# A change to a kernel

A Trainium2 kernel in raw Bass. Each change is traced through the code before it is run; then its result is given, and at the end why.

## The inputs

From the reference program:

~~~python
kernel_name = 'mk_xattn_ffn_d2_seqx_r2_54a787'
~~~

The reference program's inputs, by name, type and shape:

~~~text
x: float32 [2, 2048, 512]
ctx_1024: float32 [2, 128, 512]
itok_BxS_0_511: int32 [2, 2048]
L0_xattn_Wq: float32 [512, 512]
L0_xattn_Wkv: float32 [1024, 512]
L0_xattn_Wo: float32 [512, 512]
L0_ffn_rhs: float32 [512, 512]
L1_xattn_in_proj_weight: float32 [1536, 512]
L1_xattn_in_proj_bias: float32 [1536]
L1_xattn_out_w: float32 [512, 512]
L1_xattn_out_b: float32 [512]
L1_ffn_w_switch: float32 [512, 8]
L1_ffn_b_switch: float32 [8]
L1_ffn_w1: float32 [8, 512, 2048]
L1_ffn_b1: float32 [8, 2048]
L1_ffn_w2: float32 [8, 2048, 512]
L1_ffn_b2: float32 [8, 512]
~~~

## The kernel

This version passes the check below. Parts that the changes do not touch are left out, as marked.

~~~python
import numpy as np
import concourse.bass as bass
from concourse import mybir
from contextlib import ExitStack
P = 128
B, S, D = 2, 2048, 512
T = B * S
KEYS = 128
H, HD = 16, 32
KC = D // P
HPC = H // KC
SUP = 512
NSUB = SUP // P
NSUP = T // SUP
NSUP_B = NSUP // B
NT = T // P
E, F = 8, 2048
CAP = T // 2 // E
RT = CAP // P
NU, UF = 4, F // 4
UC = UF // P
# ... lines 22 to 29 left out
X_BANK = (0, 1, 0, 1)
NS = 2 * NSUP
RING = 6
def build(nc, x, ctxT, segT, seg, wq0, wkv0, wo0, rhs, wqkv1, bq1, bk1, bv1, wo1, bo1,
# ... lines 34 to 39 left out
    inv_dram = nc.dram_tensor("inv_scratch", [2, HPC, KC * SUP], fp32, kind="Internal").ap()
    x_tiles = x.rearrange("(n p) d -> n p d", p=P)
    x2_tiles = x2_dram.rearrange("(n p) d -> n p d", p=P)
    out_tiles = out.rearrange("(n p) d -> n p d", p=P)
    slot_tiles = slots_dram.rearrange("(n p) d -> n p d", p=P)
    ctx = ExitStack()
    with ctx:
# ... lines 47 to 50 left out
        def sb(name, shape, dt):
            return attn.enter_context(nc.sbuf_tensor(name, shape, dt))
        def sem(name):
            return ctx.enter_context(nc.semaphore(name))
        ident = keep("ident", [P, P], fp32)
# ... lines 56 to 66 stand in the diff
        c_raw = sb("c_raw", [P, RING, SUP], fp32)
        inv = sb("inv", [P, SUP], fp32)
        wo_hi, wo_lo = sb("wo_hi", [P, KC, D], f32r), sb("wo_lo", [P, KC, D], f32r)
        cT_hi = sb("cT_hi", [P, KC, SUP], f32r)
        with nc.sbuf_tensor("c_full", [P, KC, SUP], fp32) as c_full:
            pass
        cT_lo = sb("cT_lo", [P, KC, SUP], f32r)
        xb = sb("xb", [P, NSUB, D], fp32)
        xs0 = sb("xs0", [P, NSUB, ROW], fp32)
        xs1 = sb("xs1", [P, NSUB, ROW], fp32)
        xn = sb("xn", [P, NSUB, D], fp32)
# ... lines 78 to 101 left out
        t_shift = sb("t_shift", [P, NSUB], fp32)
# ... lines 103 to 110 left out
        wsw_sb = sb("wsw_sb", [P, KC, HD], fp32)
        bsw_sb = sb("bsw_sb", [P, 1], fp32)
        pick = sb("pick", [P, E], fp32)
        logits, expl = sb("logits", [P, NSUB, E], fp32), sb("expl", [P, NSUB, E], fp32)
        top8, top_at = sb("top8", [P, NSUB, 8], fp32), sb("top_at", [P, NSUB, 8], u32)
        route, psum_e, pmax, scale_t = (sb("route", [P, NSUB], fp32), sb("psum_e", [P, NSUB], fp32),
                                        sb("pmax", [P, NSUB], fp32), sb("scale_t", [P, NSUB], fp32))
        lane8 = sb("lane8", [P, E], fp32)
        onehot = sb("onehot", [P, NSUB, E], bf16)
        upto, onesb = sb("upto", [P, P], bf16), sb("onesb", [P, P], bf16)
        carry, place = sb("carry", [P, E], fp32), sb("place", [P, NSUB, E], fp32)
        pos, full = sb("pos", [P, NSUB], fp32), sb("full", [P, NSUB], fp32)
        slot_f, slot = sb("slot_f", [P, NSUB], fp32), sb("slot", [P, NSUB], u32)
        token_num = sb("token_num", [P, NT], i32)
        logP = q_sets[:, :, :].rearrange("p a b -> p (a b)").bitcast(fp32)
# ... lines 126 to 128 left out
        wk_stage = (probs[:, :, :], xn[:, :, :])
        wv_stage = (c_raw[:, 0:KC, :], xs0[:, :, 0:D])
        ctxT_sb = xb[:, 0:2, :].rearrange("p a (c n) -> p (a c) n", c=2)
        def flat(a):
# ... lines 133 to 138 stand in the diff
        moe = ExitStack()
        ctx.enter_context(moe)
        def mb(name, shape, dt):
            return moe.enter_context(nc.sbuf_tensor(name, shape, dt))
        NR = NU
# ... lines 144 to 156 left out
        e_var_eps = mb("e_var_eps", [P, RT], fp32)
        e_rstd = mb("e_rstd", [P, RT], fp32)
# ... lines 159 to 166 stand in the diff
                ("ctx", "wk0", "wv0", "wk1", "wv1", "wq0", "wo0", "wq1", "wo1", "rhs", "small", "bv", "bo")}
# ... lines 168 to 176 left out
        xb_load = [sem(f"xb_load{j}") for j in range(NSUB)]
# ... lines 178 to 182 left out
        q_done, q_hi_done, q_lo_done = sem("q_done"), sem("q_hi_done"), sem("q_lo_done")
        r_done, max_done, m_done, aux_done = sem("r_done"), sem("max_done"), sem("m_done"), sem("aux_done")
        st_done, exp_done = sem("st_done"), sem("exp_done")
        pv_done, craw_done, sum_done = sem("pv_done"), sem("craw_done"), sem("sum_done")
        inv_done, inv_store, invb_load = sem("inv_done"), sem("inv_store"), sem("invb_load")
        c_mul, c_hi_done, c_lo_done = sem("c_mul"), sem("c_hi_done"), sem("c_lo_done")
        o_done, res_done, xb_biased = sem("o_done"), sem("res_done"), sem("xb_biased")
# ... lines 190 to 194 left out
        rt_done, rt_evac, r_log, r_log_evac, r_lt, r_lt_evac = (
            sem("rt_done"), sem("rt_evac"), sem("r_log"), sem("r_log_evac"), sem("r_lt"), sem("r_lt_evac"))
# ... lines 197 to 203 stand in the diff
        tokn_load, tok_load, b2_load = sem("tokn_load"), sem("tok_load"), sem("b2_load")
# ... lines 205 to 208 left out
        e_y, e_yb, e_yout, e_id, y_store = sem("e_y"), sem("e_yb"), sem("e_yout"), sem("e_id"), sem("y_store")
# ... lines 210 to 216 stand in the diff
        def batch(s):
            return s % NSUP // NSUP_B
        def ahead(e, u, steps, more):
            if u + steps < NU:
                return e, u + steps
            return (e + 1, u + steps - NU) if more else None
        def mm3(out, a_hi, a_lo, b_hi, b_lo, start, stop):
            nc.tensor.matmul(out, a_hi, b_hi, start=start, stop=False)
            nc.tensor.matmul(out, a_hi, b_lo, start=False, stop=False)
            return nc.tensor.matmul(out, a_lo, b_hi, start=False, stop=stop)
        def wait(e, s, v):
            if not isinstance(v, int) or v > 0:
                e.wait_ge(s, v)
# ... lines 230 to 232 left out
        def cols128(n):
            return slice(n * P, (n + 1) * P)
        def head(g):
            return slice(HD * g, HD * (g + 1))
        def real(s):
            return 0 <= s < NS
        block = ctx.enter_context(nc.Block())
        @block.sync
        def _(sp):
            def load(dst, src, s):
                sp.dma_start(dst, src).then_inc(s, 16)
            def chunked(w):
                return w.rearrange("(k p) n -> p k n", p=P)
            def load_x(s, j, dst, sems):
                if layer(s) == 1:
                    sp.wait_ge(x2_store[j], 16 * (s - NSUP + 1))
                load(dst[:, j, :], (x_tiles, x2_tiles)[layer(s)][NSUB * (s % NSUP) + j, :, :], sems[j])
# ... lines 250 to 275 left out
            def w1_load(e, u):
                load(w1_raw[:, u, :, :], w1_u[e, u, :, :, :], w_load[0][u])
            def w2_load(e, u):
                load(w2_raw[:, u, :, :], w2_u[e, u, :, :, :], w_load[1][u])
            def unit_loads(e, u):
                wait(sp, w_lo_done[0], NU * (e - 1) + u + 1)
                w1_load(e, u)
                wait(sp, w_lo_done[1], NU * (e - 1) + u + 1)
                w2_load(e, u)
            def expert(e, more, units=True):
                for u in range(NU):
                    if units:
                        unit_loads(e, u)
# ... lines 289 to 295 stand in the diff
                        sp.wait_ge(xT_done, NSUB * (X - 1) + j + 1)
                        load_x(X, j, xa, xa_load)
                if 0 < X < NSUP:
                    sp.wait_ge(seg_clamped, X)
                    load_seg(X)
                if i == -1:
                    sp.wait_ge(wq_done, 1)
# ... lines 303 to 313 left out
                if i == 3:
                    sp.wait_ge(rhs_done, KC)
                    load(w_stage, chunked(wqkv1[:, 0:D]), ld_w["wq1"])
                if i == 7:
                    sp.wait_ge(wq_done, 2)
# ... lines 319 to 340 stand in the diff
                        if layer(TT) == 0:
# ... lines 342 to 356 stand in the diff
                expert(e, True)
            expert(E - 1, False)
        @block.gpsimd
        def _(pool):
# ... lines 361 to 401 left out
            def tail_root(s, h):
                inverse_root(t_var_eps[:, 2 * h:2 * h + 2], t_mean_var[:, 2 * h:2 * h + 2, 1],
                             t_rstd[:, 2 * h:2 * h + 2], t_aggr, NSUB * s + 2 * h + 2,
                             t_var, 2 * s + h + 1, t_rstd_done)
# ... lines 406 to 452 left out
            def bias_xb(s, j):
                pool.wait_ge(xb_load[j], 16 * (s + 1))
                if s == NSUP and j == 0:
                    pool.wait_ge(ld_w["bo"], 16)
                g_.tensor_tensor(xb[:, j, :], xb[:, j, :], bo_sb, ALU.add).then_inc(xb_biased, 1)
            def scatter_rows(s):
                wait_apart(pool, r_slot, s - NSUP + 1)
                if s == NSUP:
                    pool.wait_ge(slot_zero, 16 * E * RT)
                for j in range(NSUB):
# ... lines 463 to 469 stand in the diff
                if i == -2:
                    sets(0)
                    continue
                if real(O) and layer(O) == 1:
# ... lines 474 to 490 left out
                if i == 1:
                    pool.wait_ge(rhs_amax, 1)
                    pool.wait_ge(v_evac, 2 * B)
                    g_.partition_all_reduce(rscale[:, :], xn[:, 0, :], P,
                                            bass.bass_isa.ReduceOp.absmax).then_inc(rhs_all, 1)
                if real(O):
                    tail_root(O, 0)
                if 0 <= X < NSUP and X > 0:
# ... lines 499 to 504 stand in the diff
            def scatter(e):
                for r in range(RT):
                    wait_apart(pool, e_yout, RT * e + r + 1)
                    pool.indirect_dma_start(
                        out, bass.IndirectOffsetOnAxis(ap=tok_id[:, r:r + 1], axis=0),
# ... lines 510 to 515 stand in the diff
            scatter(E - 1)
            pool.wait_ge(y_store, 16 * E * RT)
        @block.scalar
        def _(act):
# ... lines 520 to 535 left out
            def exps(s, m):
                for g in range(HPC):
                    act.wait_ge(st_done, HPC * (KC * s + m) + g + 1)
                    if g == 0:
                        wait(act, sum_done, KC * s + m)
                    a.activation(probs[:, g, :], st_bank[g][:, :], ACT.Exp).then_inc(exp_done, 1)
            def q_high(s, m):
                act.wait_ge(q_done, KC * s + m + 1)
                wait(act, st_done, HPC * (KC * (s - 1) + m + 1))
                if layer(s) == 0:
                    a.activation(qT_hi[:, m, :], q_bank[:, :], ACT.Copy).then_inc(q_hi_done, 1)
                else:
                    a.activation(qT_hi[:, m, :], q_bank[:, :], ACT.Identity,
                                 bias=bq_sb[:, m:m + 1]).then_inc(q_hi_done, 1)
# ... lines 550 to 563 stand in the diff
                a.activation(xa[:, j, :], xa[:, j, :], ACT.Identity, bias=shift[:, j:j + 1],
                             scale=rstd[:, j:j + 1]).then_inc(xn_done, 1)
            def x_high(s, j):
                act.wait_ge(xT_done, NSUB * s + j + 1)
                wait(act, q_done, KC * s)
                a.activation(xT_hi[:, :, cols128(j)],
                             st_bank[X_BANK[j]][:, :].rearrange("p (k t) -> p k t", k=KC),
                             ACT.Copy).then_inc(xT_hi_done, 1)
            def aux_copy(s):
                act.wait_ge(m_done, s + 1)
                wait(act, st_done, HPC * KC * s)
                a.activation(aux[:, :], st_bank[3][:, :], ACT.Copy).then_inc(aux_done, 1)
            def tail_norm(s, j):
# ... lines 577 to 587 stand in the diff
                for j in (2 * h, 2 * h + 1):
                    a.activation(xn[:, j, :], xn[:, j, :], ACT.Identity, bias=magic[:, 0:1],
                                 scale=linv[:, j:j + 1]).then_inc(f_q, 1)
                wait(act, f_T, 2 * s + h)
                for j in (2 * h, 2 * h + 1):
                    act.wait_ge(f_q, NSUB * s + j + 1)
                    a.activation(zb[:, j % 2, :], xn[:, j, :], ACT.Identity, bias=magic[:, 1:2]).then_inc(f_z, 1)
            def z_copy(s, h):
                act.wait_ge(f_T, 2 * s + h + 1)
                wait(act, f_acc, NSUB * s + 2 * h)
                a.activation(zT[:, :, :, :].rearrange("p a k t -> p (a k t)"), o_bank[:, :].bitcast(bf16),
                             ACT.Copy).then_inc(f_T_evac, 1)
            def route_copy(s, j):
                act.wait_ge(rt_done, NSUB * (s - NSUP) + j + 1)
# ... lines 602 to 614 stand in the diff
            def wq_high(L):
                act.wait_ge(ld_w[f"wq{L}"], 16)
                wait(act, q_done, KC * NSUP * L)
                a.activation(wq_hi[:, :, :], w_stage, ACT.Copy, scale=SCALE).then_inc(wq_hi_done, 1)
            def wo_high(L):
                act.wait_ge(ld_w[f"wo{L}"], 16)
                wait(act, o_done, NT * L)
                a.activation(wo_hi[:, :, :], w_stage, ACT.Copy).then_inc(wo_hi_done, 1)
# ... lines 623 to 625 left out
            act.wait_ge(bias_scaled, 1)
# ... lines 627 to 633 stand in the diff
                if i > -2:
# ... lines 635 to 703 left out
                if mid:
                    c_copy(i, 3)
                if fr:
                    aux_copy(F)
                if i == NSUP - 2:
# ... lines 709 to 714 stand in the diff
                a.activation(w1_hi[:, u % 2, :, :], w1_raw[:, u, :, :], ACT.Copy).then_inc(w_hi_done[0], 1)
            def w2_high(e, u):
                act.wait_ge(w_load[1][u], 16 * (e + 1))
                wait(act, e_y, NU * e + u - 1)
                a.activation(w2_hi[:, u % 2, :, :], w2_raw[:, u, :, :], ACT.Copy).then_inc(w_hi_done[1], 1)
            def hidden(e, u):
                c = NU * e + u
                wait(act, e_hlo, c - 1)
                for f in range(UC):
                    if f % 2 == 0:
                        act.wait_ge(e_h, RT * c + f // 2 + 1)
                    a.activation(hid[:, u % 2, f, :], hT_bank[u % 2][f // 2][:, CAP * (f % 2):CAP * (f % 2 + 1)], ACT.Relu,
                                 bias=b1_sb[:, bass.ds(c * UC + f, 1)]).then_inc(e_relu, 1)
# ... lines 728 to 730 left out
            def rows_high(e):
                wait(act, e_h, RT * NU * e)
                for r in range(RT):
                    act.wait_ge(e_T, RT * e + r + 1)
                    a.activation(tT_hi[:, :, cols128(r)], tt_bank[r][:, :].rearrange("p (k t) -> p k t", k=KC),
                                 ACT.Copy).then_inc(e_T_hi, 1)
            act.wait_ge(sum_done, KC * NS)
# ... lines 738 to 743 stand in the diff
            w1_high(0, 1)
# ... lines 745 to 762 left out
        def _(dve):
# ... lines 764 to 881 left out
            def inverse(s, h):
                half = slice(SUP // 2 * h, SUP // 2 * (h + 1))
                if h == 0:
                    dve.wait_ge(sum_done, KC * (s + 1))
                    wait(dve, inv_store, 16 * s)
                v.reciprocal(inv[:, half], sum_bank[:, half]).then_inc(inv_done, 1)
            def c_scale(s, m):
                n = KC * s + m
# ... lines 890 to 900 stand in the diff
                if layer(s) == 0:
                    dve.wait_ge(xb_load[j], 16 * (s + 1))
                    wait(dve, x2_store[j], 16 * s)
                    if s == 0:
                        dve.wait_ge(v_done, 2 * B)
                else:
                    dve.wait_ge(xb_biased, NSUB * (s - NSUP) + j + 1)
# ... lines 908 to 914 stand in the diff
                    v.bn_stats(t_moments[:, j, :], xs_of(s)[:, j, 0:D]).then_inc(t_stats, 1)
                for j in (2 * h, 2 * h + 1):
                    wait_apart(dve, t_stats, NSUB * s + j + 1)
                    v.bn_aggr(t_mean_var[:, j, :], t_moments[:, j, :]).then_inc(t_aggr, 1)
            def tail_shift(s, h):
                two = slice(2 * h, 2 * h + 2)
                dve.wait_ge(t_rstd_done, 2 * s + h + 1)
                v.scalar_tensor_tensor(t_shift[:, two], t_mean_var[:, two, 0], -1.0, t_rstd[:, two],
                                       ALU.mult, ALU.mult).then_inc(t_shift_done, 1)
# ... lines 924 to 940 left out
            def link(ins):
                count[0] += 1
                ins.then_inc(r_step, 1)
                dve.wait_ge(r_step, count[0])
            def mark(ins):
                count[0] += 1
                ins.then_inc(r_step, 1)
# ... lines 948 to 954 stand in the diff
                    mark(v.max(top8[:, j, :], logits[:, j, :]))
                dve.wait_ge(r_step, count[0])
                v.tensor_tensor(expl[:, :, :], logits[:, :, :],
                                top8[:, :, 0:1].to_broadcast([P, NSUB, E]), ALU.subtract).then_inc(r_negtop, 1)
                for j in range(NSUB):
                    mark(v.max_index(top_at[:, j, :], top8[:, j, :], logits[:, j, :]))
                dve.wait_ge(r_step, count[0])
                link(v.tensor_copy(route[:, :], top_at[:, :, 0]))
                v.tensor_tensor(onehot[:, :, :], lane8[:, :].unsqueeze(1).to_broadcast([P, NSUB, E]),
                                route[:, :].unsqueeze(2).to_broadcast([P, NSUB, E]), ALU.is_equal)\
                    .then_inc(r_hot, 1)
            def place_tokens(s):
                n = s - NSUP
                dve.wait_ge(r_exp, n + 1)
                link(v.tensor_reduce(psum_e[:, :], expl[:, :, :], AX.X, ALU.add))
                link(v.reciprocal(pmax[:, :], psum_e[:, :]))
# ... lines 971 to 979 stand in the diff
                mark(v.tensor_scalar(full[:, :], pos[:, :], CAP + 0.5, float(NOWHERE), ALU.is_gt, ALU.mult))
                link(v.scalar_tensor_tensor(slot_f[:, :], route[:, :], float(CAP), pos[:, :], ALU.mult, ALU.add))
                link(v.tensor_tensor(slot_f[:, :], slot_f[:, :], full[:, :], ALU.add))
                mark(v.tensor_copy(xs_of(s)[:, :, D + 1], scale_t[:, :]))
                mark(v.tensor_copy(xs_of(s)[:, :, D].bitcast(i32), token_num[:, NSUB * n:NSUB * (n + 1)]))
                wait(dve, slot_store, 16 * NSUB * n)
# ... lines 986 to 992 stand in the diff
            v.tensor_copy(identb[:, :], ident[:, :]).then_inc(dve_consts, 1)
# ... lines 994 to 997 left out
            dve.wait_ge(ld_w["small"], 16 * len(SMALL))
# ... lines 999 to 1005 stand in the diff
                if i > -2:
                    if oo:
                        inverse(O, 0)
# ... lines 1009 to 1096 left out
                if i > -2 and oo:
                    tail_stat(O, 1)
                if i == NSUP - 2:
# ... lines 1100 to 1105 stand in the diff
                                ALU.subtract).then_inc(w_lo_done[0], 1)
            def w2_low(e, u):
                dve.wait_ge(w_hi_done[1], NU * e + u + 1)
# ... lines 1109 to 1130 left out
            def results(e):
# ... lines 1132 to 1135 left out
                for r in range(RT):
                    v.tensor_tensor(y_sb[:, r, :], y_bank[r][:, :], b2_sb[:, :], ALU.add).then_inc(e_yb, 1)
                v.tensor_copy(tok_id[:, :], tok[:, :, D].bitcast(i32)).then_inc(e_id, 1)
                for r in range(RT):
                    dve.wait_ge(e_yb, RT * e + r + 1)
                    v.scalar_tensor_tensor(y_sb[:, r, :], y_sb[:, r, :], tok[:, r, D + 1:D + 2], tok[:, r, 0:D],
# ... lines 1142 to 1147 stand in the diff
            rows_low(0)
            w1_low(0, 1)
# ... lines 1150 to 1171 left out
        def _(pe):
# ... lines 1173 to 1254 left out
            def scores(s, m):
# ... lines 1256 to 1279 left out
                for g in range(HPC):
                    t.matmul(st_bank[g][:, :], kaux[head(g), m, :], aux[head(g), :],
                             start=False, stop=True).then_inc(st_done, 1)
            def weighted(s, m):
                L, b, n = layer(s), batch(s), HPC * (KC * s + m + 1)
# ... lines 1285 to 1300 stand in the diff
                for g in range(HPC):
                    h = HPC * m + g
                    mm = t.matmul(pv_bank[head(g), :], v_sb[:, L, b, HD * h:HD * (h + 1)],
                                  probs[:, g, :], start=True, stop=True, tile_position=(0, HD * g))
                mm.then_inc(pv_done, 1)
                for g in range(HPC):
                    mm = t.matmul(sum_bank[head(g), :], ones_sum[:, m, :], probs[:, g, :],
                                  start=(m == 0), stop=(m == KC - 1), tile_position=(0, HD * g))
                mm.then_inc(sum_done, 1)
            def project_out(s, j):
                if j == 0:
                    pe.wait_ge(wo_done, layer(s) + 1)
                    if s == 0:
                        pe.wait_ge(v_evac, 2 * B)
                    if 0 <= s - 1 < NSUP:
# ... lines 1316 to 1326 stand in the diff
                pe.wait_ge(f_z, NSUB * s + 2 * h + 2)
                if h == 0:
                    pe.wait_ge(res_done, NSUB * (s + 1))
# ... lines 1330 to 1332 left out
                for r in range(2):
                    for k in range(KC):
                        mm = t.transpose(bank[:, cols128(KC * r + k)], zb[:, r, cols128(k)], identb[:, :])
                mm.then_inc(f_T, 1)
            def int8_product(s, j):
# ... lines 1338 to 1340 left out
                if j < 2:
                    pe.wait_ge(exp_done, HPC * KC * (s + 2) + j + 1)
                elif j == 2:
                    pe.wait_ge(craw_done, KC * (s + 2) + 1)
                dst = (st_bank[0], st_bank[1], pv_bank, o_bank)[j]
                for k in range(KC):
                    mm = t.matmul(dst[:, :], zT[:, j % 2, k, :], rq[:, k, :], start=(k == 0), stop=(k == KC - 1))
                mm.then_inc(f_acc, 1)
# ... lines 1349 to 1385 stand in the diff
                pe.wait_ge(r_hot, s - NSUP + 1)
# ... lines 1387 to 1400 stand in the diff
                if i > -2:
# ... lines 1402 to 1480 left out
                if mid:
# ... lines 1482 to 1487 stand in the diff
                    wait(pe, e_T_lo, RT * (e - 1) + r + 1)
                    for k in range(KC):
                        mm = t.transpose(tt_bank[r][:, cols128(k)], tokn[:, r, cols128(k)], ident[:, :])
                    mm.then_inc(e_T, 1)
            def hidden(e, u):
# ... lines 1493 to 1497 left out
                for f in range(UC):
                    dst = hT_bank[u % 2][f // 2][:, CAP * (f % 2):CAP * (f % 2 + 1)]
                    for k in range(KC):
                        mm = mm3(dst, w1_hi[:, u % 2, k, cols128(f)], w1_lo[:, u % 2, k, cols128(f)],
# ... lines 1502 to 1539 left out
    bias = np.asarray(L1_xattn_in_proj_bias)
# ... lines 1541 to 1561 left out
~~~

## The check

Each version is built for the chip and then run in the instruction-level simulator with its race detector on. The run must end, and the outputs must be finite and agree with the reference within bounds. A version can fail by a data race, a semaphore race, a deadlock, NaN or inf, wrong values, a read of memory that it has not written, or a refusal by the build. The simulator fills memory that was never written with NaN and refuses most reads of bytes that still belong to an earlier tile. The race detector takes semaphore waits and drains, with what follows from them, as order. Queue order serves between TensorE's matmuls and transposes, except in the row-tile case below; on another engine it does not order a compute instruction's write after an earlier compute instruction's read, whatever the distance. It also counts as data races, when nothing orders them, two engines on one PSUM bank and 32-partition quadrant, reads included; two matmuls from different row tiles of one tiling mode into one bank and quadrant; and two Pool instructions in which different Q7 cores both read or both write the same 16 partitions, the cores being counted from each operand's start partition. A wait on an engine's compute instruction covers its earlier compute instructions. Most reads of SBUF or PSUM bytes last written under another tensor's name are refused, padding included.

## Change 1, to the kernel above

~~~diff
--- before.py
+++ after.py
@@ -56,11 +56,15 @@
         eps_half = keep("eps_half", [P, 8], fp32)
         b1_sb = keep("b1_sb", [P, E * NU * UC], fp32)
         wq_hi, wq_lo = sb("wq_hi", [P, KC, D], f32r), sb("wq_lo", [P, KC, D], f32r)
+        with nc.sbuf_tensor("c_raw_last", [P, KC // 2, SUP], fp32) as c_raw_last:
+            pass
         xT_hi, xT_lo = sb("xT_hi", [P, KC, SUP], f32r), sb("xT_lo", [P, KC, SUP], f32r)
         xa = sb("xa", [P, NSUB, D], fp32)
         k_row = sb("k_row", [P, KC, HPC * KEYS], f32r)
         kT_hi = sb("kT_hi", [P, 2, B, KC, KEYS], f32r)
         kT_lo = sb("kT_lo", [P, 2, B, KC, KEYS], f32r)
+        with nc.sbuf_tensor("c_full_last", [P, KC, SUP], fp32) as c_full_last:
+            pass
         qT_hi, qT_lo = sb("qT_hi", [P, KC, SUP], f32r), sb("qT_lo", [P, KC, SUP], f32r)
         probs = sb("probs", [KEYS, HPC, SUP], fp32)
         v_sb = sb("v_sb", [KEYS, 2, B, D], fp32)
@@ -133,6 +137,15 @@
             return a.rearrange("p a b -> p (a b)").bitcast(fp32).rearrange("p (k t) -> p k t", k=KC)
         xrT = (flat(rq[:, 0:2, :]), flat(rq[:, 2:4, :]), flat(zb[:, :, :]),
                zT[:, :, :, :].rearrange("p a k t -> p (a k t)").bitcast(fp32).rearrange("p (k t) -> p k t", k=KC))
+        LAST = NS - 1
+        def raw_of(s, m):
+            if s == LAST and m >= KC // 2:
+                return c_raw_last[:, m - KC // 2, :]
+            return c_raw[:, (KC * s + m) % RING, :]
+        def c_of(s):
+            return (c_full, cT_hi, cT_lo) if s < LAST else (c_full_last, qT_lo, qT_hi)
+        def xn_of(s):
+            return probs if s == LAST - 1 else xn
         def xs_of(s):
             return xs0 if s < NSUP or (s - NSUP) % 2 else xs1
         attn.close()
@@ -159,8 +172,17 @@
         tok_id = mb("tok_id", [P, RT], u32)
         banks = [ctx.enter_context(nc.psum_tensor(f"bank{i}", [P, 512], fp32)) for i in range(8)]
         st_bank, pv_bank, sum_bank, o_bank, q_bank = banks[0:4], banks[4], banks[5], banks[6], banks[7]
-        counts = pv_bank[:, 2 * NSUB * E:(3 * NSUB + 1) * E]
         hT_bank, y_bank, tt_bank = (banks[0:2], banks[6:8]), banks[2:4], banks[4:6]
+        def out_bank(s, j):
+            return st_bank[0] if s >= LAST - 1 and j % 2 else o_bank
+        def rt_bank(s, j):
+            if s >= LAST - 1:
+                return st_bank[1 + j % 2]
+            return (o_bank, pv_bank if s < LAST - 2 else q_bank)[j % 2]
+        def log_bank(s):
+            return q_bank if s in (LAST - 2, LAST) else pv_bank
+        def counts(s):
+            return log_bank(s)[:, 2 * NSUB * E:(3 * NSUB + 1) * E]
         def r_bank(m, j):
             return (st_bank[j], (st_bank[2], st_bank[3], pv_bank, q_bank)[j])[m == KC - 1]
         ld_w = {n: sem("ld_" + n) for n in
@@ -197,7 +219,7 @@
         r_step, r_negtop, r_exp, r_hot, r_cum, r_place, r_slot, r_plain = (
             sem("r_step"), sem("r_negtop"), sem("r_exp"), sem("r_hot"), sem("r_cum"), sem("r_place"),
             sem("r_slot"), sem("r_plain"))
-        plain_store, slot_store = sem("plain_store"), sem("slot_store")
+        plain_store, plain_late, slot_store = sem("plain_store"), sem("plain_late"), sem("slot_store")
         w_load = [[sem(f"w{n}_load{r}") for r in range(NR)] for n in (1, 2)]
         w_hi_done = [sem(f"w{n}_hi_done") for n in (1, 2)]
         w_lo_done = [sem(f"w{n}_lo_done") for n in (1, 2)]
@@ -210,7 +232,8 @@
         SMALL = [(seg_col[:, :], segT), (bq_sb[:, :], bq1), (bk_sb[:, :], bk1),
                  (wsw_sb[:, :, 0:E], wsw.rearrange("(k p) n -> p k n", p=P)), (bsw_sb[0:E, :], bsw), (b1_sb[:, :], b1)]
         ROUTE_STEPS = 22
-        PLAIN_ALL = 16 * NT
+        PLAIN_ALL = 16 * NSUB * (NSUP - 2)
+        LATE_ALL = 16 * NSUB * 2
         SLOTS_ALL = 16 * NT
         def layer(s):
             return s // NSUP
@@ -289,7 +312,22 @@
                 if more:
                     rows_load(e + 1)
                 result_loads(e)
-            for i in range(-2, NS + 2):
+            def inverse_rows(s):
+                sp.wait_ge(inv_done, 2 * (s + 1))
+                load(inv_dram[s % 2, :, :].rearrange("g (m n) -> (g m) n", m=KC), inv[0:P:8, :], inv_store)
+                sp.wait_ge(inv_store, 16 * (s + 1))
+                if s < LAST:
+                    wait(sp, o_done, NSUB * s)
+                else:
+                    sp.wait_ge(st_done, HPC * KC * NS)
+                for g in range(HPC):
+                    load(c_of(s)[0][head(g), :, :].rearrange("p m n -> p (m n)"),
+                         inv_dram[s % 2, g:g + 1, :].to_broadcast([HD, KC * SUP]), invb_load)
+            def plain_rows(s, j):
+                n = NSUB * (s - NSUP) + j
+                sp.wait_ge(r_plain, n + 1)
+                load(out_tiles[n, :, :], xn_of(s)[:, j, :], plain_store if s < LAST - 1 else plain_late)
+            for i in range(-2, NS - 1):
                 F, X, O, TT = i + 1, i + 2, i - 1, i - 2
                 if X > 0 and real(X):
                     for j in range(NSUB):
@@ -319,22 +357,8 @@
                     load(w_stage, chunked(wo1), ld_w["wo1"])
                     sp.wait_ge(slot_zero, 16 * E * RT)
                     load(bo_sb, bo1.to_broadcast([P, D]), ld_w["bo"])
-                if i == NS - 1:
-                    sp.wait_ge(q_done, KC * NS)
-                    for u in range(NU):
-                        w1_load(0, u)
-                if i == NS:
-                    sp.wait_ge(st_done, HPC * KC * NS)
-                    for u in range(NU):
-                        w2_load(0, u)
                 if real(O):
-                    sp.wait_ge(inv_done, 2 * (O + 1))
-                    load(inv_dram[O % 2, :, :].rearrange("g (m n) -> (g m) n", m=KC), inv[0:P:8, :], inv_store)
-                    sp.wait_ge(inv_store, 16 * (O + 1))
-                    wait(sp, o_done, NSUB * O)
-                    for g in range(HPC):
-                        load(c_full[head(g), :, :].rearrange("p m n -> p (m n)"),
-                             inv_dram[O % 2, g:g + 1, :].to_broadcast([HD, KC * SUP]), invb_load)
+                    inverse_rows(O)
                 if real(TT):
                     for j in range(NSUB):
                         n = NSUB * TT + j
@@ -342,15 +366,36 @@
                             sp.wait_ge(x2_done, n + 1)
                             load(x2_tiles[n, :, :], xs0[:, j, 0:D], x2_store[j])
                         else:
-                            n -= NT
-                            sp.wait_ge(r_plain, n + 1)
-                            load(out_tiles[n, :, :], xn[:, j, :], plain_store)
-                if real(O) and real(O + 1):
+                            plain_rows(TT, j)
+                if real(O):
                     for j in range(NSUB):
                         sp.wait_ge(res_done, NSUB * O + j + 1)
                         load_x(O + 1, j, xb, xb_load)
+            inverse_rows(LAST - 1)
+            inverse_rows(LAST)
+            for j in range(2):
+                sp.wait_ge(res_done, NSUB * (LAST - 1) + j + 1)
+                load_x(LAST, j, xb, xb_load)
+            for j in range(NSUB):
+                plain_rows(LAST - 2, j)
+            for j in range(2, NSUB):
+                sp.wait_ge(res_done, NSUB * (LAST - 1) + j + 1)
+                load_x(LAST, j, xb, xb_load)
+            sp.wait_ge(q_done, KC * NS)
+            for u in range(NU):
+                if u == NU // 2:
+                    sp.wait_ge(c_mul, KC * NS)
+                w1_load(0, u)
+            for j in range(NSUB):
+                plain_rows(LAST - 1, j)
+            sp.wait_ge(st_done, HPC * KC * NS)
+            for u in range(NU):
+                w2_load(0, u)
+            for j in range(NSUB):
+                plain_rows(LAST, j)
             sp.wait_ge(slot_store, SLOTS_ALL)
             sp.wait_ge(plain_store, PLAIN_ALL)
+            sp.wait_ge(plain_late, LATE_ALL)
             rows_load(0)
             expert(0, True, units=False)
             with sp.Fori(1, E - 1) as e:
@@ -463,7 +508,7 @@
                     pool.indirect_dma_start(
                         slots_dram, bass.IndirectOffsetOnAxis(ap=slot[:, j:j + 1], axis=0),
                         xs_of(s)[:, j, :], None, bounds_check=E * CAP - 1, oob_is_err=False).then_inc(slot_store, 16)
-            for i in range(-2, NS + 2):
+            for i in range(-2, NS - 1):
                 F, X, O, TT = i + 1, i + 2, i - 1, i - 2
                 mid = real(i)
                 int8_tail = real(TT) and layer(TT) == 0
@@ -499,6 +544,19 @@
                     sets(X)
                 if real(O):
                     tail_root(O, 1)
+            for j in range(NSUB):
+                bias_xb(LAST - 1, j)
+            scatter_rows(LAST - 2)
+            tail_root(LAST - 1, 0)
+            bias_xb(LAST, 0)
+            bias_xb(LAST, 1)
+            tail_root(LAST - 1, 1)
+            bias_xb(LAST, 2)
+            bias_xb(LAST, 3)
+            tail_root(LAST, 0)
+            tail_root(LAST, 1)
+            scatter_rows(LAST - 1)
+            scatter_rows(LAST)
             def roots(e):
                 inverse_root(e_var_eps[:, :], e_mean_var[:, :, 1], e_rstd[:, :], e_aggr, RT * (e + 1),
                              e_rstd_step, e + 1, e_rstd_done)
@@ -510,6 +568,7 @@
                         y_sb[:, r, :], None, bounds_check=T - 1, oob_is_err=False).then_inc(y_store, 16)
             roots(0)
             pool.wait_ge(plain_store, PLAIN_ALL)
+            pool.wait_ge(plain_late, LATE_ALL)
             with pool.Fori(0, E - 1) as e:
                 roots(e + 1)
                 scatter(e)
@@ -550,14 +609,21 @@
             def c_copy(s, m):
                 n = KC * s + m
                 act.wait_ge(pv_done, n + 1)
-                wait(act, c_mul, n + 1 - RING)
+                if s == LAST and m >= KC // 2:
+                    act.wait_ge(q_done, KC * NS)
+                else:
+                    wait(act, c_mul, n + 1 - RING)
                 if n < RING:
                     act.wait_ge(v_done, B)
-                a.activation(c_raw[:, n % RING, :], pv_bank[:, :], ACT.Copy).then_inc(craw_done, 1)
+                a.activation(raw_of(s, m), pv_bank[:, :], ACT.Copy).then_inc(craw_done, 1)
             def c_high(s, m):
                 act.wait_ge(c_mul, KC * s + m + 1)
-                wait(act, o_done, NSUB * s)
-                a.activation(cT_hi[:, m, :], c_full[:, m, :], ACT.Copy).then_inc(c_hi_done, 1)
+                if s < LAST:
+                    wait(act, o_done, NSUB * s)
+                else:
+                    act.wait_ge(st_done, HPC * KC * NS)
+                full, hi, lo = c_of(s)
+                a.activation(hi[:, m, :], full[:, m, :], ACT.Copy).then_inc(c_hi_done, 1)
             def x_norm(s, j):
                 if j == 0:
                     act.wait_ge(x_shift, s + 1)
@@ -577,11 +643,13 @@
                 act.wait_ge(t_shift_done, 2 * s + j // 2 + 1)
                 if s <= NSUP:
                     wait(act, x2_done, NSUB * (s - 1) + j + 1)
+                elif s == LAST - 1:
+                    act.wait_ge(sum_done, KC * NS)
                 else:
-                    act.wait_ge(plain_store, 16 * NSUB * (s - NSUP))
+                    act.wait_ge(plain_store, 16 * NSUB * min(s - NSUP, NSUP - 2))
                 if s == 0:
                     act.wait_ge(rhs_done, KC)
-                a.activation(xn[:, j, :], xs_of(s)[:, j, 0:D], ACT.Identity, bias=t_shift[:, j:j + 1],
+                a.activation(xn_of(s)[:, j, :], xs_of(s)[:, j, 0:D], ACT.Identity, bias=t_shift[:, j:j + 1],
                              scale=t_rstd[:, j:j + 1]).then_inc(tn_done, 1)
             def quantise(s, h):
                 act.wait_ge(f_linv, 2 * s + h + 1)
@@ -602,13 +670,13 @@
                 if s == NSUP:
                     act.wait_ge(f_acc, NT)
                 wait(act, r_log, s - NSUP)
-                a.activation(xrT[j], (o_bank, pv_bank)[j % 2][:, :].rearrange("p (k t) -> p k t", k=KC), ACT.Copy).then_inc(rt_evac, 1)
+                a.activation(xrT[j], rt_bank(s, j)[:, :].rearrange("p (k t) -> p k t", k=KC), ACT.Copy).then_inc(rt_evac, 1)
             def logits_bias(s):
                 act.wait_ge(r_log, s - NSUP + 1)
                 wait(act, r_lt, s - NSUP)
                 if s == NSUP:
                     act.wait_ge(st_done, HPC * KC * NSUP)
-                a.activation(logP, pv_bank[:, :], ACT.Identity, bias=bsw_sb[:, 0:1]).then_inc(r_log_evac, 1)
+                a.activation(logP, log_bank(s)[:, :], ACT.Identity, bias=bsw_sb[:, 0:1]).then_inc(r_log_evac, 1)
             def choice_exp(s):
                 act.wait_ge(r_negtop, s - NSUP + 1)
                 a.activation(expl[:, :, :], expl[:, :, :], ACT.Exp).then_inc(r_exp, 1)
@@ -627,7 +695,7 @@
             for j in range(NSUB):
                 x_norm(0, j)
             wq_high(0)
-            for i in range(-2, NS + 2):
+            for i in range(-2, NS - 1):
                 F, X, O, TT = i + 1, i + 2, i - 1, i - 2
                 mid, fr, xx, oo, tt = real(i), real(F), real(X), real(O), real(TT)
                 int8_tail, route_tail = tt and layer(TT) == 0, tt and layer(TT) == 1
@@ -709,6 +777,46 @@
                     wq_high(1)
                 if i == NSUP:
                     wo_high(1)
+            route_copy(LAST - 2, 0)
+            route_copy(LAST - 2, 1)
+            exps(LAST, 0)
+            tail_norm(LAST - 2, 2)
+            tail_norm(LAST - 2, 3)
+            c_copy(LAST, 0)
+            exps(LAST, 1)
+            route_copy(LAST - 2, 2)
+            route_copy(LAST - 2, 3)
+            c_copy(LAST, 1)
+            exps(LAST, 2)
+            logits_bias(LAST - 2)
+            c_copy(LAST, 2)
+            exps(LAST, 3)
+            for m in range(KC):
+                c_high(LAST - 1, m)
+            c_copy(LAST, 3)
+            choice_exp(LAST - 2)
+            tail_norm(LAST - 1, 0)
+            tail_norm(LAST - 1, 1)
+            for m in range(KC):
+                c_high(LAST, m)
+            route_copy(LAST - 1, 0)
+            route_copy(LAST - 1, 1)
+            tail_norm(LAST - 1, 2)
+            tail_norm(LAST - 1, 3)
+            route_copy(LAST - 1, 2)
+            route_copy(LAST - 1, 3)
+            logits_bias(LAST - 1)
+            choice_exp(LAST - 1)
+            tail_norm(LAST, 0)
+            tail_norm(LAST, 1)
+            route_copy(LAST, 0)
+            route_copy(LAST, 1)
+            tail_norm(LAST, 2)
+            tail_norm(LAST, 3)
+            route_copy(LAST, 2)
+            route_copy(LAST, 3)
+            logits_bias(LAST)
+            choice_exp(LAST)
             def w1_high(e, u):
                 act.wait_ge(w_load[0][u], 16 * (e + 1))
                 wait(act, e_h, RT * (NU * e + u - 1))
@@ -738,6 +846,7 @@
             act.wait_ge(o_done, NSUB * NS)
             w2_high(0, 0)
             act.wait_ge(plain_store, PLAIN_ALL)
+            act.wait_ge(plain_late, LATE_ALL)
             act.wait_ge(slot_store, 16 * NT)
             w1_high(0, 0)
             rows_high(0)
@@ -890,11 +999,13 @@
                 if m == 0:
                     dve.wait_ge(invb_load, 16 * HPC * (s + 1))
                     dve.wait_ge(craw_done, KC * (s + 1))
-                v.tensor_tensor(c_full[:, m, :], c_raw[:, n % RING, :], c_full[:, m, :],
+                full = c_of(s)[0]
+                v.tensor_tensor(full[:, m, :], raw_of(s, m), full[:, m, :],
                                 ALU.mult).then_inc(c_mul, 1)
             def c_low(s, m):
                 dve.wait_ge(c_hi_done, KC * s + m + 1)
-                v.tensor_tensor(cT_lo[:, m, :], c_full[:, m, :], cT_hi[:, m, :].bitcast(fp32),
+                full, hi, lo = c_of(s)
+                v.tensor_tensor(lo[:, m, :], full[:, m, :], hi[:, m, :].bitcast(fp32),
                                 ALU.subtract).then_inc(c_lo_done, 1)
             def residual(s, j):
                 dve.wait_ge(o_done, NSUB * s + j + 1)
@@ -908,7 +1019,7 @@
                     wait(dve, slot_store, 16 * NSUB * (s - NSUP - 1))
                     if s in (NSUP, NSUP + 1):
                         dve.wait_ge(x2_store[j], 16 * NSUP)
-                v.tensor_tensor(xs_of(s)[:, j, 0:D], o_bank[:, :], xb[:, j, :], ALU.add).then_inc(res_done, 1)
+                v.tensor_tensor(xs_of(s)[:, j, 0:D], out_bank(s, j)[:, :], xb[:, j, :], ALU.add).then_inc(res_done, 1)
             def tail_stat(s, h):
                 for j in (2 * h, 2 * h + 1):
                     dve.wait_ge(res_done, NSUB * s + j + 1)
@@ -948,7 +1059,7 @@
             def choose(s):
                 n = s - NSUP
                 dve.wait_ge(r_lt, n + 1)
-                v.tensor_copy(logits[:, :, :], pv_bank[:, 0:NSUB * E].rearrange("p (j e) -> p j e", e=E))\
+                v.tensor_copy(logits[:, :, :], log_bank(s)[:, 0:NSUB * E].rearrange("p (j e) -> p j e", e=E))\
                     .then_inc(r_lt_evac, 1)
                 wait_apart(dve, r_lt_evac, n + 1)
                 for j in range(NSUB):
@@ -971,9 +1082,9 @@
                 link(v.reciprocal(psum_e[:, :], pmax[:, :]))
                 link(v.tensor_tensor(scale_t[:, :], pmax[:, :], psum_e[:, :], ALU.mult))
                 dve.wait_ge(r_cum, n + 1)
-                link(v.tensor_tensor(place[:, :, :], counts[:, 0:NSUB * E].rearrange("p (j e) -> p j e", e=E),
+                link(v.tensor_tensor(place[:, :, :], counts(s)[:, 0:NSUB * E].rearrange("p (j e) -> p j e", e=E),
                                      carry[:, :].unsqueeze(1).to_broadcast([P, NSUB, E]), ALU.add))
-                link(v.tensor_tensor(carry[:, :], counts[:, NSUB * E:(NSUB + 1) * E], carry[:, :], ALU.add))
+                link(v.tensor_tensor(carry[:, :], counts(s)[:, NSUB * E:(NSUB + 1) * E], carry[:, :], ALU.add))
                 dve.sem_inc(r_place, 1)
                 link(v.tensor_tensor(place[:, :, :], place[:, :, :], onehot[:, :, :], ALU.mult))
                 link(v.tensor_reduce(pos[:, :], place[:, :, :], AX.X, ALU.add))
@@ -986,7 +1097,7 @@
                 v.tensor_scalar(slot[:, :], slot_f[:, :], -1.0, 0.0, ALU.add, ALU.add).then_inc(r_slot, 1)
                 assert count[0] == ROUTE_STEPS * (n + 1)
             def plain(s, j):
-                v.scalar_tensor_tensor(xn[:, j, :], xn[:, j, :], scale_t[:, j:j + 1], xs_of(s)[:, j, 0:D],
+                v.scalar_tensor_tensor(xn_of(s)[:, j, :], xn_of(s)[:, j, :], scale_t[:, j:j + 1], xs_of(s)[:, j, 0:D],
                                        ALU.mult, ALU.add).then_inc(r_plain, 1)
             x_stat(0)
             dve.wait_ge(consts_ready, 2)
@@ -999,7 +1110,7 @@
             v.tensor_scalar(bq_sb[:, :], bq_sb[:, :], SCALE, 0.0, ALU.mult, ALU.add).then_inc(bias_scaled, 1)
             last_key()
             wq_low(0)
-            for i in range(-2, NS + 2):
+            for i in range(-2, NS - 1):
                 F, X, O, TT = i + 1, i + 2, i - 1, i - 2
                 mid, fr, xx, oo, tt = real(i), real(F), real(X), real(O), real(TT)
                 int8_tail, route_tail = tt and layer(TT) == 0, tt and layer(TT) == 1
@@ -1100,6 +1211,47 @@
                     wq_low(1)
                 if i == NSUP:
                     wo_low(1)
+            inverse(LAST - 1, 0)
+            tail_shift(LAST - 2, 1)
+            inverse(LAST - 1, 1)
+            for m in range(KC):
+                c_scale(LAST - 1, m)
+            for m in range(KC):
+                c_low(LAST - 1, m)
+            inverse(LAST, 0)
+            inverse(LAST, 1)
+            residual(LAST - 1, 0)
+            choose(LAST - 2)
+            residual(LAST - 1, 1)
+            place_tokens(LAST - 2)
+            tail_stat(LAST - 1, 0)
+            residual(LAST - 1, 2)
+            tail_shift(LAST - 1, 0)
+            for j in range(NSUB):
+                plain(LAST - 2, j)
+            residual(LAST - 1, 3)
+            tail_stat(LAST - 1, 1)
+            for m in range(KC):
+                c_scale(LAST, m)
+            tail_shift(LAST - 1, 1)
+            for m in range(KC):
+                c_low(LAST, m)
+            residual(LAST, 0)
+            choose(LAST - 1)
+            residual(LAST, 1)
+            tail_stat(LAST, 0)
+            residual(LAST, 2)
+            tail_shift(LAST, 0)
+            residual(LAST, 3)
+            tail_stat(LAST, 1)
+            place_tokens(LAST - 1)
+            tail_shift(LAST, 1)
+            for j in range(NSUB):
+                plain(LAST - 1, j)
+            choose(LAST)
+            place_tokens(LAST)
+            for j in range(NSUB):
+                plain(LAST, j)
             def w1_low(e, u):
                 dve.wait_ge(w_hi_done[0], NU * e + u + 1)
                 v.tensor_tensor(w1_lo[:, u % 2, :, :], w1_raw[:, u, :, :], w1_hi[:, u % 2, :, :].bitcast(fp32),
@@ -1142,6 +1294,7 @@
                                            ALU.mult, ALU.add).then_inc(e_yout, 1)
             w2_low(0, 0)
             dve.wait_ge(plain_store, PLAIN_ALL)
+            dve.wait_ge(plain_late, LATE_ALL)
             dve.wait_ge(slot_store, SLOTS_ALL)
             rows_norm(0)
             w1_low(0, 0)
@@ -1285,16 +1438,16 @@
                 pe.wait_ge(exp_done, n)
                 wait(pe, craw_done, KC * s + m)
                 if m == 0:
-                    if s - 2 >= NSUP:
+                    if NSUP <= s - 2 < LAST - 2:
                         pe.wait_ge(rt_evac, NSUB * (s - 2 - NSUP) + 2)
                     if s == 0:
                         pe.wait_ge(v_evac, B)
                     wait(pe, inv_done, 2 * s)
                 elif m == 1 and 0 <= s - 2 < NSUP:
                     pe.wait_ge(f_deq, NSUB * (s - 2) + 3)
-                elif m == 1 and s - 2 >= NSUP:
+                elif m == 1 and NSUP <= s - 2 < LAST - 2:
                     pe.wait_ge(r_log_evac, s - 2 - NSUP + 1)
-                elif m == 2 and s - 2 >= NSUP:
+                elif m == 2 and NSUP <= s - 2 < LAST - 2:
                     pe.wait_ge(r_place, s - 2 - NSUP + 1)
                 elif m == KC - 1 and real(s + 1):
                     pe.wait_ge(max_done, NSUB * (KC * (s + 1) + 3) + 3)
@@ -1316,11 +1469,12 @@
                         pe.wait_ge(f_deq, NSUB * s)
                     elif s > NSUP:
                         pe.wait_ge(rt_evac, NSUB * (s - NSUP))
-                wait(pe, res_done, NSUB * s + j)
+                wait(pe, res_done, NSUB * s + j - (s >= LAST - 1 and j > 0))
+                c_hi, c_lo = c_of(s)[1:]
                 for k in range(KC):
                     if j == 0:
                         pe.wait_ge(c_lo_done, KC * s + k + 1)
-                    mm = mm3(o_bank[:, :], cT_hi[:, k, cols128(j)], cT_lo[:, k, cols128(j)],
+                    mm = mm3(out_bank(s, j)[:, :], c_hi[:, k, cols128(j)], c_lo[:, k, cols128(j)],
                              wo_hi[:, k, :], wo_lo[:, k, :], k == 0, k == KC - 1)
                 mm.then_inc(o_done, 1)
             def int8_transpose(s, h):
@@ -1349,37 +1503,44 @@
             def route_transpose(s, j):
                 n = s - NSUP
                 pe.wait_ge(tn_done, NSUB * s + j + 1)
-                if j == 0:
+                if s >= LAST - 1:
+                    pe.wait_ge(rt_evac, NSUB * n + j - 1)
+                elif j == 0:
                     pe.wait_ge(res_done, NSUB * (s + 1))
+                elif j == 1 and s < LAST - 2:
+                    pe.wait_ge(craw_done, KC * (s + 2))
+                    wait(pe, r_place, n)
                 elif j == 1:
-                    pe.wait_ge(craw_done, KC * min(s + 2, NS))
-                    wait(pe, r_place, n)
+                    pe.wait_ge(q_lo_done, KC * NS)
                 elif j == 2:
                     pe.wait_ge(rt_evac, NSUB * n + 1)
                 else:
                     pe.wait_ge(rt_evac, NSUB * n + 2)
-                    if real(s + 2):
+                    if s < LAST - 2:
                         pe.wait_ge(craw_done, KC * (s + 2) + 1)
-                dst = (o_bank, pv_bank)[j % 2]
+                dst = rt_bank(s, j)
                 for k in range(KC):
-                    mm = t.transpose(dst[:, cols128(k)], xn[:, j, cols128(k)], ident[:, :])
+                    mm = t.transpose(dst[:, cols128(k)], xn_of(s)[:, j, cols128(k)], ident[:, :])
                 mm.then_inc(rt_done, 1)
             def route_logits(s):
                 n = s - NSUP
                 pe.wait_ge(consts_ready, 7)
                 pe.wait_ge(rt_evac, NSUB * (n + 1))
+                if s >= LAST - 1:
+                    pe.wait_ge(craw_done, KC * NS)
+                    pe.wait_ge(r_place, n - 1)
                 for j in range(NSUB):
                     for k in range(KC):
-                        mm = t.matmul(pv_bank[head(k), cols128(j)], wsw_sb[:, k, :], xrT[j][:, k, :],
+                        mm = t.matmul(log_bank(s)[head(k), cols128(j)], wsw_sb[:, k, :], xrT[j][:, k, :],
                                       start=True, stop=True, tile_position=(0, HD * k))
                 mm.then_inc(r_log, 1)
             def logits_back(s):
                 n = s - NSUP
                 wait_apart(pe, r_log_evac, n + 1)
-                if real(s + 2):
+                if s < LAST - 2:
                     pe.wait_ge(craw_done, KC * (s + 2) + 2)
                 for j in range(NSUB):
-                    mm = t.matmul(pv_bank[:, E * j:E * (j + 1)], logP[:, cols128(j)], pick[:, :],
+                    mm = t.matmul(log_bank(s)[:, E * j:E * (j + 1)], logP[:, cols128(j)], pick[:, :],
                                   start=True, stop=True)
                 mm.then_inc(r_lt, 1)
             def route_counts(s):
@@ -1387,14 +1548,14 @@
                 for j in range(NSUB + 1):
                     for k in range(min(j, NSUB - 1) + 1):
                         full_tile = k < j
-                        mm = t.matmul(counts[:, E * j:E * (j + 1)], (onesb if full_tile else upto)[:, :],
+                        mm = t.matmul(counts(s)[:, E * j:E * (j + 1)], (onesb if full_tile else upto)[:, :],
                                       onehot[:, k, :], start=(k == 0), stop=(k == min(j, NSUB - 1)))
                 mm.then_inc(r_cum, 1)
             pe.wait_ge(ld_w["ctx"], 16)
             for m in range(KC):
                 project_k(0, m)
             pe.wait_ge(consts_ready, 1)
-            for i in range(-2, NS + 2):
+            for i in range(-2, NS - 1):
                 F, X, O, TT = i + 1, i + 2, i - 1, i - 2
                 mid, fr, xx, oo, tt = real(i), real(F), real(X), real(O), real(TT)
                 int8_tail, route_tail = tt and layer(TT) == 0, tt and layer(TT) == 1
@@ -1482,6 +1643,41 @@
                     weighted(i, 3)
                 if fr:
                     maxima(F)
+            route_transpose(LAST - 2, 0)
+            route_transpose(LAST - 2, 1)
+            scores(LAST, 0)
+            weighted(LAST, 0)
+            scores(LAST, 1)
+            route_transpose(LAST - 2, 2)
+            route_transpose(LAST - 2, 3)
+            weighted(LAST, 1)
+            scores(LAST, 2)
+            route_logits(LAST - 2)
+            weighted(LAST, 2)
+            scores(LAST, 3)
+            logits_back(LAST - 2)
+            weighted(LAST, 3)
+            project_out(LAST - 1, 0)
+            project_out(LAST - 1, 1)
+            route_counts(LAST - 2)
+            project_out(LAST - 1, 2)
+            project_out(LAST - 1, 3)
+            route_transpose(LAST - 1, 0)
+            route_transpose(LAST - 1, 1)
+            project_out(LAST, 0)
+            route_transpose(LAST - 1, 2)
+            route_transpose(LAST - 1, 3)
+            project_out(LAST, 1)
+            route_logits(LAST - 1)
+            project_out(LAST, 2)
+            logits_back(LAST - 1)
+            project_out(LAST, 3)
+            route_counts(LAST - 1)
+            for j in range(NSUB):
+                route_transpose(LAST, j)
+            route_logits(LAST)
+            logits_back(LAST)
+            route_counts(LAST)
             def rows_transpose(e):
                 for r in range(RT):
                     pe.wait_ge(e_xn, RT * e + r + 1)
~~~

### Trace

Step 1. The diff in order.
- SBUF: `c_raw_last` (4 KiB) is placed over the start of `xT_hi`, and `c_full_last` (8 KiB) over `qT_hi`.
- Helpers: `raw_of`, `c_of` (last super: `c_full_last`, `qT_lo`, `qT_hi`), and `xn_of` (`probs` for s=14).
- PSUM: `out_bank`, `rt_bank`, `log_bank`, `counts(s)`. From s=14, `st_bank[0]` takes odd output tiles and `st_bank[1]`/`[2]` take route transposes. Logits go to `q_bank` for s=13 and 15.
- Semaphores: `plain_late`, with `PLAIN_ALL` = 16*4*6 = 384 and `LATE_ALL` = 128.
- SP: `inverse_rows`, `plain_rows`, loop bound NS-1, written-out tail.
- Pool, ACT, DVE, PE: loop bound NS-1 and written-out tails. Waits change in `c_copy`, `c_high`, `tail_norm`, `weighted`, `project_out`, `route_transpose`, `route_logits` and `logits_back`.

Step 2. Constants: NSUP=8, NS=16, LAST=15, NSUB=KC=HPC=4. The last loop trip is i=14, with O=13, TT=12. The tails hold scores(15), outputs 14 and 15, and routes 13, 14 and 15.

Step 3. Is `c_raw_last` free when written? `c_copy(15,2)` and `c_copy(15,3)` wait `q_done` ≥ 64, after the last q product reads `xT_hi`. Writer and reader both go through `raw_of`, so the name agrees. Slots for n=60, 61 are 0 and 1, last used by n=54, 55. The wait `c_mul` ≥ 55 and 56 covers them. This closes.

Step 4. Is `c_full_last` free? SP waits `sp.wait_ge(st_done, HPC * KC * NS)` = 256, and `c_high(15)` does too. DMA and DVE write it as `c_full_last`, ACT and DVE read it as such, then `c_low` writes `qT_hi`, which PE reads. Names match.

Step 5. Could `invb_load` be met by mixed increments? `inverse_rows(15)` needs `inv_done` 32. DVE gives that only after `c_scale(14)` has waited for 16*4*15 = 960. No mixture is possible.

Step 6. Route 13 on PE. `route_transpose(13,0)` waits `res_done` 56 and writes `o_bank`. (13,1) waits `q_lo_done` 64 and writes `q_bank`. (13,2) waits `rt_evac` 21 and (13,3) waits 22. The body of `maxima(15)`, which bears on the last maximum read of `q_bank`, is left out; it stands earlier on the same queue. `weighted(15,m)` drops its route waits, and `pv_bank` no longer serves route 13; route 12 was closed by `r_place` 5 at `weighted(14,2)`.

Step 7. Does the first part of the tails progress? ACT copies (13,0) and (13,1), then exps(15,0), `tail_norm(13,2)`, `tail_norm(13,3)`, `c_copy(15,0)`. PE needs exps(15,0) for `weighted(15,0)`, `tn_done` 55 for (13,2), and `craw_done` 61 for `weighted(15,1)`. Each stands earlier on ACT. `tail_norm(13,2)` needs `t_shift_done` 28, the second DVE tail call. Supers 13 and 15 reach `sum_done` 64 without a cycle.

Step 8. Outputs 14. `project_out(14,0)` takes the branch `elif s > NSUP:` with `pe.wait_ge(rt_evac, NSUB * (s - NSUP))` = 24. The copies of supers 8 to 13 total exactly 24, and (13,3) was transposed earlier. (14,1) waits `res_done` 56, (14,2) waits 57, and (14,3) waits 58, matching the alternating banks. `weighted(15,3)` has already waited `exp_done` 256, so `st_bank[0]` is free.

Step 9. Route 14, first half. `route_transpose(14,0)` waits `tn_done` 57 and `rt_evac` 23. (14,1) waits 58 and 24. ACT reaches `tail_norm(14,0)` and (14,1) after `choice_exp(13)`, with `t_shift_done` 29 from DVE. Pool supplies the root after `scatter_rows(13)`. Both transposes issue, and `rt_done` becomes 26. After `c_high(15,m)`, ACT runs `route_copy(14,0)` and (14,1), so `rt_evac` becomes 26.

Step 10. Next on PE comes `project_out(LAST, 0)`, placed before `route_transpose(LAST - 1, 2)`. What does its j==0 branch require at s=15? `0 <= s - 1 < NSUP` is 0 <= 14 < 8, false. `elif s > NSUP` is true. The wait is `rt_evac` ≥ 4*(15-8) = 28. The diff leaves that line as context and changes only the later `res_done` wait.

Step 11. Can 28 be reached? The printed increment of `rt_evac` is the one in `route_copy`, one per call. The passing waits (21, 22 and 24 above) agree with that count. Numbers 27 and 28 belong to `route_copy(14,2)` and (14,3). Those first execute `act.wait_ge(rt_done, NSUB * (s - NSUP) + j + 1)` = 27 and 28. The 27th `rt_done` comes from `route_transpose(14,2)`, directly after `project_out(15,0)` in PE program order. PE holds at 28 with `rt_evac` at 26, and ACT holds at `rt_done` 27 with the value at 26. Nobody else supplies either count.

Step 12. Could TensorE pass the waiting instruction? The Trainium skill's tensor engine page states that only LDWEIGHTS is pulled ahead, and matmuls stay in program order. The transpose stands in that order behind the blocked `wait_ge`. The cycle is independent of timing.

Step 13. Remaining places, briefly. `route_logits(14)` asks `r_place` 5, and 15 asks 6, matching two alternating banks. DVE later waits `o_done` 61 in `residual(15,0)`, SP waits `r_plain` for super 14, and Pool waits `t_aggr` 62. All hang behind the same point. The MoE overlay over `probs`, and whether `w2_high(0,0)` or `w2_low(0,0)` touches it before `plain_late`, depends on left-out lines. Those instructions come after `o_done` 64, which is never reached.

Step 14. Weighing. The early banks and overlays traced above close on their printed waits, except the last maximum read of `q_bank`, which rests on left-out lines. The interleaving of `project_out(15,0)` ahead of the second half of route 14 conflicts with the retained `rt_evac` ≥ 28 wait. That is certain on every schedule and precedes any possible MoE overlay race. The forecast is a deadlock between PE and ACT.

Verdict before the run: it deadlocks (chance of passing: 3 in 100).

### Result

The version deadlocked.

~~~text
DeadlockException: Deadlock detected!
simulate(): machine quiescent with 5 timeline(s) still parked — deadlock:
  Core 0: PE waits for ACT, ACT waits for PE.
  The program has branches, so an instruction said to be still to come may never run.
  Core 0: PE is stuck at I-12885 (EventSemaphore, just before kernel.py:247): rt_evac (Sem199) is 26 and must be >= 28. ACT I-3564 (Activation, kernel.py:673) would add 1, but comes 1 instruction after I-3563, where ACT is stuck; 5 more instructions would add to it.
  Core 0: ACT is stuck at I-3563 (EventSemaphore, just before kernel.py:673): rt_done (Sem198) is 26 and must be >= 27. PE I-12906 (Matmult, kernel.py:1523) would add 1, but comes 17 instructions after I-12885, where PE is stuck; 5 more instructions would add to it.
  Core 0: DVE is stuck at I-6622 (EventSemaphore, just before kernel.py:1022): o_done (Sem175) is 60 and must be >= 61. PE I-12900 (Matmult, kernel.py:249) would add 1, but comes 12 instructions after I-12885, where PE is stuck; 3 more instructions would add to it.
  Core 0: PL is stuck at I-1498 (EventSemaphore, just before kernel.py:440): t_aggr (Sem179) is 60 and must be >= 62. DVE I-6652 (BNStatsAggregate, kernel.py:1029) would add 1, but comes 20 instructions after I-6622, where DVE is stuck; 3 more instructions would add to it.
  Core 0: SP is stuck at I-667 (DMACopy, kernel.py:266): r_plain (Sem211) is 24 and must be >= 25. DVE I-6706 (TensorScalarPtr, kernel.py:1100) would add 1, but comes 51 instructions after I-6622, where DVE is stuck; 7 more instructions would add to it.
~~~

## Trying a fix

Steps 10 and 11 found this: PE parks before `project_out(LAST, 0)` at `rt_evac` 26 of 28, and ACT at `rt_done` 26 of 27. Route 14 no longer uses `o_bank`, so the retained `elif s > NSUP:` branch must exclude LAST.

~~~diff
--- before.py
+++ after.py
@@ -1468,5 +1468,5 @@
                     if 0 <= s - 1 < NSUP:
                         pe.wait_ge(f_deq, NSUB * s)
-                    elif s > NSUP:
+                    elif NSUP < s < LAST:
                         pe.wait_ge(rt_evac, NSUB * (s - NSUP))
                 wait(pe, res_done, NSUB * s + j - (s >= LAST - 1 and j > 0))
~~~

`project_out(14,0)` already waits for 24 copies, the last routes through `o_bank`, and `res_done` 60 covers every residual of super 14. PE can then reach `route_transpose(14,2)`, and `choose(14)` needs only work placed before `project_out(15,3)`. The remaining risk is a fault hidden behind the deadlock: `w2_high(0,0)` and `w2_low(0,0)` run before `plain_late`, and their overlay addresses rest on left-out lines. The traced counts make passing likely. Chance of passing: 83 in 100.

The patched version passed the check.

The patched version passed; it was not run on a chip. The run confirms that the s=15 wait closed the cycle and that no second fault stood behind it in this check. The patch cures the fault and gives up nothing of the change: `res_done` 60 still guards `o_bank`. "PE parks before `project_out(LAST, 0)`" is not exact: PE parks inside that call, at its own wait ahead of its first matmul. The forecast's overlay risk rested on left-out lines, as it says.

## Why change 1 failed

A wait that guards a buffer has to be ordered after that buffer's earlier readers, and must not need an increment that depends on work queued later on the waiting engine. Before the change the routes of every super of the second layer passed through `o_bank`, so the count was a real guard there; the loop lines that kept it reachable are left out.

The Trainium skill's tensor engine page says that only LDWEIGHTS is pulled ahead of matmuls in flight, so a chip should hang too (inferred, not run).

The trace in hindsight. The forecast was right. Steps 10 and 11 decided it, and step 12 closed the escape by reordering. One clause is false: step 14 says that the deadlock precedes any possible MoE overlay race. The message has SP at `r_plain` 25, in `plain_rows(LAST - 1, 0)`, so SP had already issued the four `w1_load(0, u)` into the MoE tensor `w1_raw`. Step 6 left the last maximum read of `q_bank` to unprinted lines, and step 13 left the MoE overlay on `probs` open. The deadlock stops `w2_high(0, 0)` and `w2_low(0, 0)`, the two that step 13 names, from being reached, but not the `w1_load` calls, whose place in memory is not printed. The pass of the patched version settles these points for the checker, since the patch touches none of them.

To carry over. When a software-pipelined tail is written out in a new interleaving, recompute every wait kept inside the moved helpers for the last indices. Check that each awaited increment needs nothing queued later on the waiting engine, especially where the buffer the wait guarded has moved to another bank.
